# Four-layer residual graph network as one raw Bass kernel: five engine streams in a software pipeline over 32 graphs, with split fp32r matmuls and hand-placed semaphores

A Trainium2 kernel in raw Bass, reviewed for correctness before it was run.

## The reference

~~~python
import numpy as np
import jax
import jax.numpy as jnp
def _softmax(x, axis=-1):
    return jax.nn.softmax(x, axis=axis)
def _gelu(x):
    return jax.nn.gelu(x, approximate=True)
def _silu(x):
    return jax.nn.silu(x)
def _sigmoid(x):
    return jax.nn.sigmoid(x)
def _layernorm(x, axis=-1, eps=1e-05):
    m = jnp.mean(x, axis=axis, keepdims=True)
    v = jnp.var(x, axis=axis, keepdims=True)
    return (x - m) / jnp.sqrt(v + eps)
def _scatter_add(tgt, idx, src, axis=0):
    return tgt.at[idx].add(src)
def _segment_sum(src, seg, n):
    return jax.ops.segment_sum(src, seg, n)
kernel_name = 'mk_adj_resnorm_d4_adj_r2_e26872'
def setup_inputs(seed: int=0):
    np.random.seed(seed)
    _w = jnp.asarray
    def _rec_inputs():
        import jax
        import jax.numpy as jnp
        _gk = jax.random.key(seed)
        x = 7.22e-05 + 1 * jax.random.normal(jax.random.fold_in(_gk, 1), (32, 256, 256), jnp.float32)
        _a = jax.random.bernoulli(jax.random.fold_in(_gk, 2), 0.015625, (32, 256, 256))
        _a = jnp.logical_or(_a, jnp.swapaxes(_a, -1, -2))
        _a = jnp.logical_or(_a, jnp.eye(256, dtype=bool))
        _af = _a.astype(jnp.float32)
        _af = _af * jax.random.uniform(jax.random.fold_in(_gk, 3), (32, 256, 256), jnp.float32, 0.05, 1)
        adj = _af
        return (x, adj)
    x, adj = _rec_inputs()
    def _L0_gnn_setup():
        import jax, jax.numpy as jnp
        import numpy as np
        B, N, D_IN, D_OUT = (4, 2048, 256, 256)
        key = jax.random.key(seed)
        k1, k2, k3, k4 = jax.random.split(key, 4)
        x = jax.random.normal(k1, (B, N, D_IN), dtype=jnp.float32)
        A_shape = jax.random.uniform(k2, (B, N, N), dtype=jnp.float32)
        w = jax.random.normal(k3, (D_IN, D_OUT), dtype=jnp.float32)
        a = jax.random.normal(k4, (D_OUT,), dtype=jnp.float32)
        return {'x': x, 'A_shape': A_shape, 'w': w, 'a': a}
    _L0_gnn_all = _L0_gnn_setup()
    _L0_gnn_in = {k: v for k, v in _L0_gnn_all.items() if k in ('w', 'a')}
    del _L0_gnn_all
    def _L1_gnn_setup():
        import jax, jax.numpy as jnp
        import numpy as np
        B, N, F_IN, F_HID, F_OUT = (32, 512, 256, 256, 256)
        def _gcn_layer(x, adj, W, b):
            support = jnp.einsum('bnf,fh->bnh', x, W)
            return jnp.einsum('bnm,bmh->bnh', adj, support) + b
        key = jax.random.key(seed)
        ks = jax.random.split(key, 8)
        def xavier(k, fan_in, fan_out):
            bound = float(np.sqrt(6.0 / (fan_in + fan_out)))
            return jax.random.uniform(k, (fan_in, fan_out), jnp.float32, -bound, bound)
        return {'batch_graph': jax.random.normal(ks[0], (B, N, F_IN), jnp.float32), 'adj': jax.random.uniform(ks[1], (B, N, N), jnp.float32), 'W1': xavier(ks[2], F_IN, F_HID), 'b1': jnp.zeros((F_HID,), jnp.float32), 'W2': xavier(ks[3], F_HID, F_HID), 'b2': jnp.zeros((F_HID,), jnp.float32), 'W3': xavier(ks[4], F_HID, F_OUT), 'b3': jnp.zeros((F_OUT,), jnp.float32)}
    _L1_gnn_all = _L1_gnn_setup()
    _L1_gnn_in = {k: v for k, v in _L1_gnn_all.items() if k in ('W1', 'b1', 'W2', 'b2', 'W3', 'b3')}
    del _L1_gnn_all
    def _L2_gnn_setup():
        import jax, jax.numpy as jnp
        import numpy as np
        B, N, DIN, DOUT = (8, 1024, 256, 256)
        EDGE_P = 0.01
        def _gcn_norm(adj):
            A = (adj != 0).astype(adj.dtype)
            eye = jnp.eye(A.shape[-1], dtype=A.dtype)
            A = jnp.maximum(A, eye)
            deg = A.sum(axis=-1)
            dinv = jnp.where(deg > 0, jax.lax.rsqrt(deg), 0.0)
            return dinv[..., :, None] * A * dinv[..., None, :]
        key = jax.random.key(seed)
        k1, k2, k3, k4 = jax.random.split(key, 4)
        inputs = jax.random.normal(k1, (B, N, DIN), dtype=jnp.float32)
        adj = (jax.random.uniform(k2, (B, N, N)) < EDGE_P).astype(jnp.float32)
        W = jax.random.normal(k3, (DIN, DOUT), dtype=jnp.float32) / np.sqrt(DIN)
        b = jax.random.normal(k4, (DOUT,), dtype=jnp.float32) * 0.01
        return {'inputs': inputs, 'adj': adj, 'W': W, 'b': b}
    _L2_gnn_all = _L2_gnn_setup()
    _L2_gnn_in = {k: v for k, v in _L2_gnn_all.items() if k in ('W', 'b')}
    del _L2_gnn_all
    def _L3_gnn_setup():
        import jax, jax.numpy as jnp
        import numpy as np
        EPS = 1e-06
        key = jax.random.key(seed)
        k1, k2, k3 = jax.random.split(key, 3)
        B, N, F, O = (8, 2048, 256, 256)
        x = jax.random.normal(k1, (B, N, F), dtype=jnp.float32)
        adj = jax.random.uniform(k2, (B, N, N), dtype=jnp.float32)
        W = jax.random.normal(k3, (O, 2 * F), dtype=jnp.float32) * (1.0 / np.sqrt(2 * F))
        return {'x': x, 'adj': adj, 'W': W}
    _L3_gnn_all = _L3_gnn_setup()
    _L3_gnn_in = {k: v for k, v in _L3_gnn_all.items() if k in ('W',)}
    del _L3_gnn_all
    return {'x': x, 'adj': adj, 'L0_gnn_w': _L0_gnn_in['w'], 'L0_gnn_a': _L0_gnn_in['a'], 'L1_gnn_W1': _L1_gnn_in['W1'], 'L1_gnn_b1': _L1_gnn_in['b1'], 'L1_gnn_W2': _L1_gnn_in['W2'], 'L1_gnn_b2': _L1_gnn_in['b2'], 'L1_gnn_W3': _L1_gnn_in['W3'], 'L1_gnn_b3': _L1_gnn_in['b3'], 'L2_gnn_W': _L2_gnn_in['W'], 'L2_gnn_b': _L2_gnn_in['b'], 'L3_gnn_W': _L3_gnn_in['W']}
def reference(x, adj, L0_gnn_w, L0_gnn_a, L1_gnn_W1, L1_gnn_b1, L1_gnn_W2, L1_gnn_b2, L1_gnn_W3, L1_gnn_b3, L2_gnn_W, L2_gnn_b, L3_gnn_W):
    import jax
    import jax.numpy as jnp
    def _L0_gnn_ref(x, A_shape, w, a):
        import jax, jax.numpy as jnp
        import numpy as np
        B, N, D_IN, D_OUT = (4, 2048, 256, 256)
        y = x @ w
        s = y @ a
        A = s[..., :, None] + s[..., None, :]
        A = jnp.tanh(A / 8.0) * 8.0
        A = jnp.where(A >= 0, A, 0.1 * A)
        A = jnp.exp(A) * A_shape
        A = A / jnp.sum(A, axis=-1, keepdims=True)
        A = A * jnp.sum(A_shape, axis=-1, keepdims=True)
        out = A @ x @ w
        return out
    def _L1_gnn_ref(batch_graph, adj, W1, b1, W2, b2, W3, b3):
        import jax, jax.numpy as jnp
        import numpy as np
        B, N, F_IN, F_HID, F_OUT = (32, 512, 256, 256, 256)
        def _gcn_layer(x, adj, W, b):
            support = jnp.einsum('bnf,fh->bnh', x, W)
            return jnp.einsum('bnm,bmh->bnh', adj, support) + b
        x = jax.nn.relu(_gcn_layer(batch_graph, adj, W1, b1))
        x = jax.nn.relu(_gcn_layer(x, adj, W2, b2))
        out = _gcn_layer(x, adj, W3, b3)
        return out
    def _L2_gnn_ref(inputs, adj, W, b):
        import jax, jax.numpy as jnp
        import numpy as np
        B, N, DIN, DOUT = (8, 1024, 256, 256)
        EDGE_P = 0.01
        def _gcn_norm(adj):
            A = (adj != 0).astype(adj.dtype)
            eye = jnp.eye(A.shape[-1], dtype=A.dtype)
            A = jnp.maximum(A, eye)
            deg = A.sum(axis=-1)
            dinv = jnp.where(deg > 0, jax.lax.rsqrt(deg), 0.0)
            return dinv[..., :, None] * A * dinv[..., None, :]
        norm = _gcn_norm(adj)
        h = jnp.einsum('bnf,fo->bno', inputs, W)
        agg = jnp.einsum('bnm,bmo->bno', norm, h)
        return jnp.tanh(agg + b)
    def _L3_gnn_ref(x, adj, W):
        import jax, jax.numpy as jnp
        import numpy as np
        EPS = 1e-06
        deg = jnp.sum(adj, axis=-1, keepdims=True)
        agg = jnp.einsum('bij,bjf->bif', adj, x) / jnp.maximum(deg, EPS)
        cat = jnp.concatenate([x, agg], axis=2)
        out = jnp.einsum('bnf,of->bno', cat, W)
        return jax.nn.relu(out)
    x = _layernorm(x + _L0_gnn_ref(x, adj, L0_gnn_w, L0_gnn_a), axis=-1)
    x = _layernorm(x + _L1_gnn_ref(x, adj, L1_gnn_W1, L1_gnn_b1, L1_gnn_W2, L1_gnn_b2, L1_gnn_W3, L1_gnn_b3), axis=-1)
    x = _layernorm(x + _L2_gnn_ref(x, adj, L2_gnn_W, L2_gnn_b), axis=-1)
    x = _layernorm(x + _L3_gnn_ref(x, adj, L3_gnn_W), axis=-1)
    return x
_drawn_inputs = setup_inputs
def setup_inputs(seed=0):
    import zlib
    import numpy as np
    out = dict(_drawn_inputs(seed))
    spreads = {'L1_gnn_b1': (0.0, 0.1), 'L1_gnn_b2': (0.0, 0.48), 'L1_gnn_b3': (0.0, 0.8)}
    factors = {'L2_gnn_b': 8.0}
    for name, (base, spread) in spreads.items():
        noise = np.random.default_rng([zlib.crc32(name.encode()), seed]).standard_normal(out[name].shape)
        drawn = base * np.exp(spread * noise) if base else spread * noise
        out[name] = jnp.asarray(drawn.astype(out[name].dtype))
    for name, factor in factors.items():
        out[name] = (out[name] * factor).astype(out[name].dtype)
    return out
~~~

## The kernel

A first version; none has passed the check yet.

The kernel runs four graph layers, each with a residual add and a layer norm, on 32 graphs of 256 nodes. Up to five consecutive graphs are in flight, one pipeline stage apart. Each matmul operand except `linkT` and `ones_r` is split into an fp32r high part and remainder, so three fast passes for a product of two split operands come close to fp32 accuracy. TensorE, ScalarE, VectorE and GpSimd each run the same `step` over a four-slot input ring, with counting semaphores that carry one increment per graph. GpSimd takes the remainders that need no PSUM, the residual-plus-bias sum and the small norm arithmetic.

~~~python
from contextlib import ExitStack
import concourse.bass as bass
from concourse import mybir
P = 128
F32 = mybir.dt.float32
F32R = mybir.dt.float32r
ALU = mybir.AluOpType
ACT = mybir.ActivationFunctionType
LN_EPS = 1e-5
DEG_EPS = 1e-6
RING = 4
def exists(g):
    return not isinstance(g, int) or g >= 0
def resnorm_gnn_stack(nc, x, adj, w0, a0, w1, b1, w2, b2, w3, b3, wg, bg, wc, out):
    G, N, F = x.shape
    NT = N // P
    assert NT == 2 and F == N
    QUADS = G // RING
    with ExitStack() as ctx:
        def sb(name, shape, dt=F32):
            return ctx.enter_context(nc.sbuf_tensor(name, [P, *shape], dt))
        def split(name, width=F):
            return sb(name + "_hi", [NT, width], F32R), sb(name + "_lo", [NT, width], F32R)
        def sem(name):
            return ctx.enter_context(nc.semaphore(name))
        eye = sb("eye", [NT, N])
        ident = eye[:, 0, 0:P]
        ones = sb("ones", [2])
        ones_r = sb("ones_r", [2], F32R)
        zero2 = sb("zero2", [NT])
        eps2 = sb("eps2", [NT])
        minus_half2 = sb("minus_half2", [NT])
        wait_pad = sb("wait_pad", [1])
        w0_raw = sb("w0_raw", [NT, F + 2])
        wa_col = sb("wa_col", [NT])
        raws = {n: sb(n + "_raw", [NT, F]) for n in ("w1", "w2", "w3", "wg")}
        wc_raw = sb("wc_raw", [NT, 2 * F])
        junk = sb("junk", [F])
        a_rows = sb("a_rows", [F])
        b3_rows = sb("b3_rows", [NT, F])
        bg_rows = sb("bg_rows", [NT, F])
        b1_col = sb("b1_col", [NT])
        b2_col = sb("b2_col", [NT])
        W0 = split("w0", F + 2)
        W1, W2, W3, WG = split("w1"), split("w2"), split("w3"), split("wg")
        WS, WN = split("w_self"), split("w_neigh")
        x_in = [sb(f"x_in{k}", [NT, F]) for k in range(RING)]
        adj_in = [sb(f"adj_in{k}", [NT, N]) for k in range(RING)]
        adjT = [split(f"adjT{k}", N) for k in range(RING)]
        linkT = [sb(f"linkT{k}", [NT, N], F32R) for k in range(RING)]
        rowsum = [sb(f"rowsum{k}", [NT]) for k in range(RING)]
        inv_deg = [sb(f"inv_deg{k}", [NT]) for k in range(RING)]
        adjT_full = [sb(f"adjT_full{k}", [NT, N]) for k in range(2)]
        xT, x1T, x2T, x3T = split("xT"), split("x1T"), split("x2T"), split("x3T")
        y = sb("y_hi", [NT, F + 2], F32R), sb("y_lo", [NT, F], F32R)
        s_col = sb("s_col", [NT])
        gate = sb("gate", [NT, N])
        gate_leaky = sb("gate_leaky", [NT, N])
        unused = sb("unused", [NT, N])
        eT_full = sb("eT_full", [NT, N])
        eT = split("eT", N)
        inv_esum = sb("inv_esum", [NT])
        ratio = sb("ratio", [NT])
        sup1, sup2, sup3 = split("sup1"), split("sup2"), split("sup3")
        h1T_full, h2T_full = sb("h1T_full", [NT, N]), sb("h2T_full", [NT, N])
        h1T, h2T = split("h1T", N), split("h2T", N)
        deg = sb("deg", [NT])
        dinv = [sb(f"dinv{k}", [NT]) for k in range(2)]
        msg = split("msg")
        agg = sb("agg", [NT, F])
        z = split("z")
        u_self = sb("u_self", [NT, F])
        pre_relu = sb("pre_relu", [NT, F])
        deg_floor = sb("deg_floor", [NT])
        res = [sb(f"res{n}", [NT, F]) for n in range(4)]
        x1 = sb("x1", [NT, F])
        x1_b3 = sb("x1_b3", [NT, F])
        x2 = [sb(f"x2_{k}", [NT, F]) for k in range(2)]
        x3 = [sb(f"x3_{k}", [NT, F]) for k in range(2)]
        x4 = [sb(f"x4_{k}", [NT, F]) for k in range(2)]
        stats = [sb(f"stats{n}", [NT, 6]) for n in range(4)]
        mean_var = [sb(f"mean_var{n}", [NT, 2]) for n in range(4)]
        var_eps = [sb(f"var_eps{n}", [NT]) for n in range(4)]
        neg_mean = [sb(f"neg_mean{n}", [NT]) for n in range(4)]
        rstd = [sb(f"rstd{n}", [NT]) for n in range(4)]
        shift = [sb(f"shift{n}", [NT]) for n in range(4)]
        BANK = 512
        psX = ctx.enter_context(nc.psum_tensor("psX", [P, 2, BANK], F32))
        psB = ctx.enter_context(nc.psum_tensor("psB", [P, 2, BANK], F32))
        psA, psC, psD, psU = (ctx.enter_context(nc.psum_tensor(n, [P, NT, F], F32)) for n in ("psA", "psC", "psD", "psU"))
        s_bcast = psX[:, 0, 0:N]
        in_sem = [sem(f"loaded{k}") for k in range(RING)]
        out_sem = [sem(f"stored{k}") for k in range(2)]
        w_sem, consts_sem, setup_w_sem, setup_hi_sem, setup_lo_sem, setup_pe_sem, wa_sem = (
            sem(n) for n in ("weights_loaded", "consts_ready", "w0_widened", "weights_hi", "weights_lo",
                             "wc_turned", "wa_ready"))
        eye_sem = sem("eye_cleared")
        (xT_mm, adjT_mm, y_mm, s_mm, Ay_mm, x1T_mm, sup1_mm, h1_mm, sup2_mm, h2_mm, sup3_mm, o3_mm, deg_mm,
         x2T_mm, msg_mm, agg_mm, x3T_mm, z_mm, u_mm, v_mm) = (sem(n) for n in (
            "xT_mm", "adjT_mm", "y_mm", "s_mm", "Ay_mm", "x1T_mm", "sup1_mm", "h1_mm", "sup2_mm", "h2_mm",
            "sup3_mm", "o3_mm", "deg_mm", "x2T_mm", "msg_mm", "agg_mm", "x3T_mm", "z_mm", "u_mm", "v_mm"))
        (xT_hi, adjT_ok, rowsum_ok, y_hi, gate_tanh, gate_ok, x1_ok, x1T_hi, sup1_hi, h1_full,
         sup2_hi, h2_full, sup3_hi, x2_ok, x2T_hi, msg_hi, agg_tanh, x3_ok, x3T_hi, z_hi, u_ok, x4_ok) = (
            sem(n) for n in ("xT_hi", "adjT_ok", "rowsum_ok", "y_hi", "gate_tanh", "gate_ok",
                             "x1_ok", "x1T_hi", "sup1_hi", "h1_full", "sup2_hi", "h2_full", "sup3_hi", "x2_ok",
                             "x2T_hi", "msg_hi", "agg_tanh", "x3_ok", "x3T_hi", "z_hi", "u_ok", "x4_ok"))
        (xT_lo, link_ok, adj_hi, gate_leaky_ok, s_ok, e_full, e_hi, esum_ok, ratio_ok, x1T_lo, sup1_lo, h1_hi, sup2_lo,
         h2_hi, sup3_lo, deg_ok, x2T_lo, msg_lo, agg_scaled, x3T_lo, z_lo, floor_ok, inv_deg_ok, v_ok) = (
            sem(n) for n in ("xT_lo", "link_ok", "adj_hi", "gate_leaky_ok", "s_ok", "e_full", "e_hi", "esum_ok", "ratio_ok",
                             "x1T_lo", "sup1_lo", "h1_hi", "sup2_lo", "h2_hi", "sup3_lo", "deg_ok", "x2T_lo",
                             "msg_lo", "agg_scaled", "x3T_lo", "z_lo", "floor_ok", "inv_deg_ok", "v_ok"))
        res_ok = [sem(f"res_ok{n}") for n in range(4)]
        stats_ok = [sem(f"stats_ok{n}") for n in range(4)]
        mv_ok = [sem(f"mean_var_ok{n}") for n in range(4)]
        adj_lo, e_lo, h1_lo, h2_lo, x1_b3_ok, dinv_ok = (
            sem(n) for n in ("adj_lo", "e_lo", "h1_lo", "h2_lo", "x1_b3_ok", "dinv_ok"))
        var_ok = [sem(f"var_ok{n}") for n in range(4)]
        rstd_ok = [sem(f"rstd_ok{n}") for n in range(4)]
        shift_ok = [sem(f"shift_ok{n}") for n in range(4)]
        N_WLOADS = 12
        N_CONSTS = 8
        block = ctx.enter_context(nc.Block())
        def steps(eng, step):
            for k in range(RING):
                step(k, 0, k)
            with eng.Fori(1, QUADS) as q:
                for k in range(RING):
                    step(q * RING + k, q, k)
            for k in range(RING):
                step(G + k, QUADS, k)
        def live(g):
            return not isinstance(g, int) or 0 <= g < G
        @block.sync
        def _(sp):
            def load(q, k):
                sp.dma_start(x_in[k][:], x_q[q, k]).then_inc(in_sem[k], 16)
                sp.dma_start(adj_in[k][:], adj_q[q, k]).then_inc(in_sem[k], 16)
            x_q = x.rearrange("(q k) (t p) f -> q k p t f", k=RING, p=P)
            adj_q = adj.rearrange("(q k) (t p) f -> q k p t f", k=RING, p=P)
            def rows(v):
                return v.rearrange("(a f) -> a f", a=1).broadcast_to([P, F])
            def cols(v):
                return v.rearrange("(t p) -> p t", p=P)
            load(0, 0)
            sp.dma_start(w0_raw[:, :, 0:F], w0.rearrange("(t p) h -> p t h", p=P)).then_inc(w_sem, 16)
            sp.dma_start(a_rows[:], rows(a0)).then_inc(w_sem, 16)
            for n, w in (("w1", w1), ("w2", w2), ("w3", w3), ("wg", wg)):
                sp.dma_start(raws[n][:], w.rearrange("(t p) h -> p t h", p=P)).then_inc(w_sem, 16)
            sp.dma_start(wc_raw[:], wc.rearrange("(t p) f -> p t f", p=P)).then_inc(w_sem, 16)
            with nc.allow_non_contiguous_dma(reason="two short columns, once"):
                sp.dma_start(b1_col[:], cols(b1)).then_inc(w_sem, 16)
                sp.dma_start(b2_col[:], cols(b2)).then_inc(w_sem, 16)
            sp.dma_start(b3_rows[:, 0, :], rows(b3)).then_inc(w_sem, 16)
            sp.dma_start(b3_rows[:, 1, :], rows(b3)).then_inc(w_sem, 16)
            sp.dma_start(bg_rows[:, 0, :], rows(bg)).then_inc(w_sem, 16)
            sp.dma_start(bg_rows[:, 1, :], rows(bg)).then_inc(w_sem, 16)
            for k in range(1, RING):
                load(0, k)
            with sp.Fori(1, QUADS) as q:
                for k in range(RING):
                    g = q * RING + k - RING
                    sp.wait_ge(adjT_mm, g + 1)
                    sp.wait_ge(rowsum_ok, g + 1)
                    sp.wait_ge(res_ok[0], g + 1)
                    load(q, k)
        @block.tensor
        def _(pe):
            def turn(dst, src, done):
                for rt in range(NT):
                    for ct in range(NT):
                        mm = pe.transpose(dst[:, ct, rt * P:(rt + 1) * P], src[:, rt, ct * P:(ct + 1) * P], ident)
                mm.then_inc(done, 1)
            def product(dst, left, right, done, widths=(F, F)):
                passes = [(l, r) for l in range(len(left)) for r in range(len(right)) if l + r < 2]
                for rt in range(NT):
                    n = 0
                    for ct in range(NT):
                        for l, r in passes:
                            w = widths[r]
                            mm = pe.matmul(dst[:, rt, 0:w], left[l][:, ct, rt * P:(rt + 1) * P],
                                           right[r][:, ct, 0:w], start=(n == 0), stop=(n == NT * len(passes) - 1),
                                           skip_group_check=True)
                            n += 1
                mm.then_inc(done, 1)
            def step(t, q, k):
                if live(t):
                    g, slot = t, k
                    pe.wait_ge(in_sem[slot], 32 * q + 32)
                    if exists(g - 1):
                        pe.wait_ge(gate_tanh, g)
                    turn(psX[:, 0, :].rearrange("p (t n) -> p t n", t=NT), x_in[slot], xT_mm)
                    if exists(g - 4):
                        pe.wait_ge(x2T_lo, g - 3)
                    turn(psA, adj_in[slot], adjT_mm)
                if live(t - 4):
                    g = t - 4
                    if live(g + 1):
                        pe.wait_ge(deg_ok, g + 2)
                    product(psU, x3T, WS, u_mm)
                if live(t - 3):
                    g = t - 3
                    pe.wait_ge(x2_ok, g + 1)
                    if live(g + 3):
                        pe.wait_ge(adjT_ok, g + 4)
                    turn(psA, x2[(k + 1) % 2], x2T_mm)
                if live(t - 2):
                    g = t - 2
                    pe.wait_ge(sup2_lo, g + 1)
                    product(psC, sup2, adjT[(k + 2) % RING], h2_mm)
                if live(t - 3):
                    g = t - 3
                    pe.wait_ge(x2T_lo, g + 1)
                    if exists(g - 1):
                        pe.wait_ge(z_lo, g)
                    product(psD, x2T, WG, msg_mm)
                if live(t - 1):
                    g = t - 1
                    pe.wait_ge(x1_ok, g + 1)
                    turn(psB[:, 0, :].rearrange("p (t n) -> p t n", t=NT), x1, x1T_mm)
                if live(t):
                    g = t
                    pe.wait_ge(xT_lo, g + 1)
                    product(psX, xT, W0, y_mm, (F + 2, F + 2))
                if live(t - 1):
                    g = t - 1
                    pe.wait_ge(x1T_lo, g + 1)
                    product(psB[:, 1, :].rearrange("p (t n) -> p t n", t=NT), x1T, W1, sup1_mm)
                if live(t - 3):
                    g = t - 3
                    pe.wait_ge(msg_lo, g + 1)
                    product(psD, (linkT[(k + 1) % RING],), msg, agg_mm)
                if live(t):
                    g = t
                    pe.wait_ge(s_ok, g + 1)
                    for rt in range(NT):
                        mm = pe.transpose(s_bcast[:, rt * P:(rt + 1) * P],
                                          s_col[:, rt:rt + 1].broadcast_to([P, P]), ident)
                    mm.then_inc(s_mm, 1)
                if live(t - 2):
                    g = t - 2
                    pe.wait_ge(h2_hi, g + 1)
                    pe.wait_ge(h2_lo, g + 1)
                    product(psC, h2T, W3, sup3_mm)
                if live(t - 4):
                    g = t - 4
                    pe.wait_ge(z_lo, g + 1)
                    pe.wait_ge(u_ok, g + 1)
                    product(psU, adjT[k], z, v_mm)
                if live(t - 1):
                    g = t - 1
                    pe.wait_ge(sup1_lo, g + 1)
                    pe.wait_ge(adj_hi, g + 1)
                    pe.wait_ge(adj_lo, g + 1)
                    product(psB[:, 0, :].rearrange("p (t n) -> p t n", t=NT), sup1, adjT[(k + 3) % RING], h1_mm)
                if live(t - 2):
                    g = t - 2
                    pe.wait_ge(sup3_lo, g + 1)
                    product(psC, adjT[(k + 2) % RING], sup3, o3_mm)
                if live(t):
                    g = t
                    pe.wait_ge(e_hi, g + 1)
                    pe.wait_ge(e_lo, g + 1)
                    if exists(g - 1):
                        pe.wait_ge(h1_full, g)
                    product(psB, eT, y, Ay_mm, (F + 2, F))
                if live(t - 2):
                    g = t - 2
                    pe.wait_ge(link_ok, g + 1)
                    if exists(g - 2):
                        pe.wait_ge(v_ok, g - 1)
                    for rt in range(NT):
                        for ct in range(NT):
                            mm = pe.matmul(psU[:, rt, 0:2], linkT[(k + 2) % RING][:, ct, rt * P:(rt + 1) * P],
                                           ones_r[:], start=(ct == 0), stop=(ct == NT - 1), skip_group_check=True)
                    mm.then_inc(deg_mm, 1)
                if live(t - 3):
                    g = t - 3
                    pe.wait_ge(x3_ok, g + 1)
                    turn(psD, x3[(k + 1) % 2], x3T_mm)
                if live(t - 1):
                    g = t - 1
                    pe.wait_ge(h1_hi, g + 1)
                    pe.wait_ge(h1_lo, g + 1)
                    if exists(g - 1):
                        pe.wait_ge(res_ok[1], g)
                    product(psC, h1T, W2, sup2_mm)
                if live(t - 3):
                    g = t - 3
                    pe.wait_ge(x3T_lo, g + 1)
                    product(psD, x3T, WN, z_mm)
            pe.wait_ge(w_sem, 16 * (N_WLOADS + 1))
            pe.wait_ge(consts_sem, N_CONSTS)
            turn(psC, wc_raw[:, :, 0:F], setup_pe_sem)
            turn(psD, wc_raw[:, :, F:2 * F], setup_pe_sem)
            pe.wait_ge(setup_lo_sem, 7)
            steps(pe, step)
        @block.scalar
        def _(act):
            def copy(dst, src, done):
                act.activation(dst, src, ACT.Identity).then_inc(done, 1)
            def apply_norm(n, dst, g, done):
                act.wait_ge(shift_ok[n], g + 1)
                for rt in range(NT):
                    ins = act.activation(dst[:, rt, :], res[n][:, rt, :], ACT.Identity, bias=shift[n][:, rt:rt + 1],
                                         scale=rstd[n][:, rt:rt + 1])
                ins.then_inc(done, 1)
            def step(t, q, k):
                if live(t):
                    g = t
                    act.wait_ge(xT_mm, g + 1)
                    copy(xT[0][:], psX[:, 0, :].rearrange("p (t n) -> p t n", t=NT), xT_hi)
                    act.wait_ge(adjT_mm, g + 1)
                    if exists(g - 2):
                        act.wait_ge(adj_lo, g - 1)
                    copy(adjT_full[k % 2][:], psA[:], adjT_ok)
                if live(t - 4):
                    g = t - 4
                    act.wait_ge(z_mm, g + 1)
                    copy(z[0][:], psD[:], z_hi)
                if live(t - 1):
                    apply_norm(0, x1, t - 1, x1_ok)
                if live(t - 4):
                    g = t - 4
                    act.wait_ge(u_mm, g + 1)
                    copy(u_self[:], psU[:], u_ok)
                if live(t - 3):
                    g = t - 3
                    act.wait_ge(x2T_mm, g + 1)
                    copy(x2T[0][:], psA[:], x2T_hi)
                if live(t - 2):
                    g = t - 2
                    act.wait_ge(h2_mm, g + 1)
                    for ht in range(NT):
                        ins = act.activation(h2T_full[:, ht, :], psC[:, ht, :], ACT.Relu, bias=b2_col[:, ht:ht + 1])
                    ins.then_inc(h2_full, 1)
                if live(t):
                    g = t
                    act.wait_ge(in_sem[k], 32 * q + 32)
                    if exists(g - 4):
                        act.wait_ge(inv_deg_ok, g - 3)
                    for rt in range(NT):
                        ins = act.activation(unused[:, rt, :], adj_in[k][:, rt, :], ACT.Identity,
                                             accum_out=rowsum[k][:, rt:rt + 1])
                    ins.then_inc(rowsum_ok, 1)
                if live(t - 3):
                    g = t - 3
                    act.wait_ge(msg_mm, g + 1)
                    act.wait_ge(dinv_ok, g + 1)
                    for rt in range(NT):
                        ins = act.activation(msg[0][:, rt, :], psD[:, rt, :], ACT.Identity,
                                             scale=dinv[(k + 1) % 2][:, rt:rt + 1])
                    ins.then_inc(msg_hi, 1)
                if live(t - 1):
                    g = t - 1
                    act.wait_ge(x1T_mm, g + 1)
                    copy(x1T[0][:], psB[:, 0, :].rearrange("p (t n) -> p t n", t=NT), x1T_hi)
                if live(t):
                    g = t
                    act.wait_ge(y_mm, g + 1)
                    copy(y[0][:, :, 0:F], psX[:, :, 0:F], y_hi)
                if live(t - 1):
                    g = t - 1
                    act.wait_ge(sup1_mm, g + 1)
                    copy(sup1[0][:], psB[:, 1, :].rearrange("p (t n) -> p t n", t=NT), sup1_hi)
                if live(t):
                    g = t
                    act.wait_ge(s_mm, g + 1)
                    for rt in range(NT):
                        ins = act.activation(gate[:, rt, :], s_bcast, ACT.Tanh, bias=s_col[:, rt:rt + 1])
                    ins.then_inc(gate_tanh, 1)
                if live(t - 3):
                    g = t - 3
                    act.wait_ge(agg_scaled, g + 1)
                    act.activation(agg[:], agg[:], ACT.Tanh).then_inc(agg_tanh, 1)
                if live(t):
                    g = t
                    act.wait_ge(gate_leaky_ok, g + 1)
                    act.activation(gate[:], gate_leaky[:], ACT.Exp, scale=8.0).then_inc(gate_ok, 1)
                if live(t - 2):
                    g = t - 2
                    act.wait_ge(sup3_mm, g + 1)
                    copy(sup3[0][:], psC[:], sup3_hi)
                if live(t - 1):
                    g = t - 1
                    act.wait_ge(h1_mm, g + 1)
                    for ht in range(NT):
                        ins = act.activation(h1T_full[:, ht, :], psB[:, 0, ht * N:(ht + 1) * N], ACT.Relu,
                                             bias=b1_col[:, ht:ht + 1])
                    ins.then_inc(h1_full, 1)
                if live(t - 3):
                    apply_norm(2, x3[(k + 1) % 2], t - 3, x3_ok)
                if live(t - 4):
                    g = t - 4
                    if exists(g - 2):
                        act.wait_ge(out_sem[k % 2], 8 * (g + 2) - 16 - 8 * (k % 2))
                    apply_norm(3, x4[k % 2], g, x4_ok)
                if live(t - 3):
                    g = t - 3
                    act.wait_ge(x3T_mm, g + 1)
                    copy(x3T[0][:], psD[:], x3T_hi)
                if live(t - 2):
                    apply_norm(1, x2[k % 2], t - 2, x2_ok)
                if live(t - 1):
                    g = t - 1
                    act.wait_ge(sup2_mm, g + 1)
                    copy(sup2[0][:], psC[:], sup2_hi)
                if live(t - 4):
                    g = t - 4
                    act.wait_ge(x4_ok, g + 1)
                    act.dma_start(out_q[q - 1, k], x4[k % 2][:]).then_inc(out_sem[k % 2], 16)
            out_q = out.rearrange("(q k) (t p) f -> q k p t f", k=RING, p=P)
            act.wait_ge(setup_w_sem, 1)
            copy(W0[0][:], w0_raw[:], setup_hi_sem)
            for n, w in (("w1", W1), ("w2", W2), ("w3", W3), ("wg", WG)):
                copy(w[0][:], raws[n][:], setup_hi_sem)
            act.wait_ge(setup_pe_sem, 2)
            copy(WS[0][:], psC[:], setup_hi_sem)
            copy(WN[0][:], psD[:], setup_hi_sem)
            steps(act, step)
            for s in out_sem:
                act.wait_ge(s, 16 * G // 2)
        @block.vector
        def _(dve):
            def rest(dst, full, hi, done):
                dve.tensor_tensor(dst, full, hi.bitcast(F32), ALU.subtract).then_inc(done, 1)
            def norm_stats(n, g):
                dve.wait_ge(res_ok[n], g + 1)
                for rt in range(NT):
                    ins = dve.bn_stats(stats[n][:, rt, :], res[n][:, rt, :])
                ins.then_inc(stats_ok[n], 1)
            def norm_mean_var(n, g):
                dve.wait_ge(stats_ok[n], g + 1)
                dve.memset(wait_pad[:], 0.0)
                for rt in range(NT):
                    ins = dve.bn_aggr(mean_var[n][:, rt, :], stats[n][:, rt, :])
                ins.then_inc(mv_ok[n], 1)
            def step(t, q, k):
                if live(t):
                    g = t
                    dve.wait_ge(xT_hi, g + 1)
                    rest(xT[1][:], psX[:, 0, :].rearrange("p (t n) -> p t n", t=NT), xT[0][:], xT_lo)
                if live(t - 4):
                    g = t - 4
                    dve.wait_ge(z_hi, g + 1)
                    rest(z[1][:], psD[:], z[0][:], z_lo)
                if live(t):
                    g = t
                    dve.wait_ge(adjT_ok, g + 1)
                    dve.scalar_tensor_tensor(out=linkT[k][:], in0=adjT_full[k % 2][:], scalar=0.0, in1=eye[:],
                                             op0=ALU.not_equal, op1=ALU.max).then_inc(link_ok, 1)
                if live(t - 1):
                    g = t - 1
                    dve.wait_ge(rowsum_ok, g + 1)
                    dve.tensor_scalar(deg_floor[:], rowsum[(k + 3) % RING][:], DEG_EPS, None,
                                      ALU.max).then_inc(floor_ok, 1)
                if live(t - 3):
                    g = t - 3
                    dve.wait_ge(x2T_hi, g + 1)
                    rest(x2T[1][:], psA[:], x2T[0][:], x2T_lo)
                if live(t - 1):
                    g = t - 1
                    dve.wait_ge(floor_ok, g + 1)
                    dve.reciprocal(inv_deg[(k + 3) % RING][:], deg_floor[:]).then_inc(inv_deg_ok, 1)
                if live(t - 2):
                    g = t - 2
                    dve.wait_ge(h2_full, g + 1)
                    dve.tensor_copy(h2T[0][:], h2T_full[:]).then_inc(h2_hi, 1)
                if live(t - 3):
                    g = t - 3
                    dve.wait_ge(msg_hi, g + 1)
                    for rt in range(NT):
                        ins = dve.scalar_tensor_tensor(
                            out=msg[1][:, rt, :], in0=psD[:, rt, :], scalar=dinv[(k + 1) % 2][:, rt:rt + 1],
                            in1=msg[0][:, rt, :].bitcast(F32), op0=ALU.mult, op1=ALU.subtract)
                    ins.then_inc(msg_lo, 1)
                if live(t - 1):
                    g = t - 1
                    dve.wait_ge(x1T_hi, g + 1)
                    rest(x1T[1][:], psB[:, 0, :].rearrange("p (t n) -> p t n", t=NT), x1T[0][:], x1T_lo)
                if live(t):
                    g = t
                    dve.wait_ge(y_hi, g + 1)
                    dve.tensor_scalar(s_col[:].rearrange("p (t c) -> p t c", c=1), psX[:, :, F:F + 1], 0.125, None,
                                      ALU.mult)
                    dve.tensor_tensor(y[1][:], psX[:, :, 0:F], y[0][:, :, 0:F].bitcast(F32),
                                      ALU.subtract).then_inc(s_ok, 1)
                if live(t - 1):
                    g = t - 1
                    dve.wait_ge(sup1_hi, g + 1)
                    rest(sup1[1][:], psB[:, 1, :].rearrange("p (t n) -> p t n", t=NT), sup1[0][:], sup1_lo)
                if live(t - 3):
                    g = t - 3
                    dve.wait_ge(agg_mm, g + 1)
                    for rt in range(NT):
                        ins = dve.scalar_tensor_tensor(
                            out=agg[:, rt, :], in0=psD[:, rt, :], scalar=dinv[(k + 1) % 2][:, rt:rt + 1],
                            in1=bg_rows[:, rt, :], op0=ALU.mult, op1=ALU.add)
                    ins.then_inc(agg_scaled, 1)
                if live(t):
                    g = t
                    dve.wait_ge(gate_tanh, g + 1)
                    dve.scalar_tensor_tensor(out=gate_leaky[:], in0=gate[:], scalar=0.1, in1=gate[:],
                                             op0=ALU.mult, op1=ALU.max).then_inc(gate_leaky_ok, 1)
                if live(t - 2):
                    g = t - 2
                    dve.wait_ge(sup3_hi, g + 1)
                    rest(sup3[1][:], psC[:], sup3[0][:], sup3_lo)
                if live(t):
                    g = t
                    dve.wait_ge(gate_ok, g + 1)
                    dve.tensor_tensor(eT_full[:], gate[:], adjT_full[k % 2][:], ALU.mult).then_inc(e_full, 1)
                    dve.wait_ge(e_full, g + 1)
                    dve.tensor_copy(eT[0][:], eT_full[:]).then_inc(e_hi, 1)
                if live(t - 3):
                    norm_stats(2, t - 3)
                if live(t - 4):
                    g = t - 4
                    dve.wait_ge(v_mm, g + 1)
                    dve.wait_ge(u_ok, g + 1)
                    for rt in range(NT):
                        ins = dve.scalar_tensor_tensor(
                            out=pre_relu[:, rt, :], in0=psU[:, rt, :], scalar=inv_deg[k][:, rt:rt + 1],
                            in1=u_self[:, rt, :], op0=ALU.mult, op1=ALU.add)
                    ins.then_inc(v_ok, 1)
                if live(t - 3):
                    norm_mean_var(2, t - 3)
                if live(t - 4):
                    g = t - 4
                    dve.wait_ge(v_ok, g + 1)
                    dve.scalar_tensor_tensor(out=res[3][:], in0=pre_relu[:], scalar=0.0, in1=x3[k % 2][:],
                                             op0=ALU.max, op1=ALU.add).then_inc(res_ok[3], 1)
                if live(t - 1):
                    g = t - 1
                    dve.wait_ge(h1_full, g + 1)
                    dve.tensor_copy(h1T[0][:], h1T_full[:]).then_inc(h1_hi, 1)
                if live(t - 4):
                    norm_stats(3, t - 4)
                if live(t):
                    g = t
                    dve.tensor_copy(adjT[k][0][:], adjT_full[k % 2][:]).then_inc(adj_hi, 1)
                if live(t - 4):
                    norm_mean_var(3, t - 4)
                if live(t - 2):
                    g = t - 2
                    dve.wait_ge(o3_mm, g + 1)
                    dve.wait_ge(x1_b3_ok, g + 1)
                    dve.tensor_tensor(res[1][:], psC[:], x1_b3[:], ALU.add).then_inc(res_ok[1], 1)
                    norm_stats(1, g)
                if live(t):
                    g = t
                    dve.wait_ge(Ay_mm, g + 1)
                    dve.reciprocal(inv_esum[:].rearrange("p (t c) -> p t c", c=1),
                                   psB[:, :, F:F + 1]).then_inc(esum_ok, 1)
                if live(t - 2):
                    g = t - 2
                    norm_mean_var(1, g)
                if live(t):
                    g = t
                    dve.wait_ge(esum_ok, g + 1)
                    dve.tensor_tensor(ratio[:], inv_esum[:], rowsum[k][:], ALU.mult).then_inc(ratio_ok, 1)
                if live(t - 2):
                    g = t - 2
                    dve.wait_ge(deg_mm, g + 1)
                    dve.tensor_copy(deg[:].rearrange("p (t c) -> p t c", c=1), psU[:, :, 0:1]).then_inc(deg_ok, 1)
                if live(t):
                    g = t
                    dve.wait_ge(ratio_ok, g + 1)
                    for rt in range(NT):
                        ins = dve.scalar_tensor_tensor(
                            out=res[0][:, rt, :], in0=psB[:, rt, 0:F], scalar=ratio[:, rt:rt + 1],
                            in1=x_in[k][:, rt, :], op0=ALU.mult, op1=ALU.add)
                    ins.then_inc(res_ok[0], 1)
                if live(t - 3):
                    g = t - 3
                    dve.wait_ge(x3T_hi, g + 1)
                    rest(x3T[1][:], psD[:], x3T[0][:], x3T_lo)
                if live(t):
                    norm_stats(0, t)
                if live(t - 1):
                    g = t - 1
                    dve.wait_ge(sup2_hi, g + 1)
                    rest(sup2[1][:], psC[:], sup2[0][:], sup2_lo)
                if live(t):
                    norm_mean_var(0, t)
            dve.memset(ones[:], 1.0).then_inc(consts_sem, 1)
            dve.memset(zero2[:], 0.0).then_inc(consts_sem, 1)
            dve.memset(eps2[:], LN_EPS).then_inc(consts_sem, 1)
            dve.memset(minus_half2[:], -0.5).then_inc(consts_sem, 1)
            dve.wait_ge(consts_sem, 5)
            dve.tensor_copy(ones_r[:], ones[:]).then_inc(consts_sem, 1)
            for rt in range(NT):
                dve.tensor_copy(y[0][:, rt, F:F + 2], ones[:]).then_inc(consts_sem, 1)
            dve.wait_ge(w_sem, 16 * (N_WLOADS + 1))
            for ct in range(NT):
                if ct:
                    dve.wait_ge(wa_sem, ct)
                dve.tensor_tensor_reduce(junk[:], w0_raw[:, ct, 0:F], a_rows[:], 1.0, 0.0, ALU.mult, ALU.add,
                                         wa_col[:, ct:ct + 1]).then_inc(wa_sem, 1)
            dve.wait_ge(wa_sem, NT)
            for c in range(2):
                ins = dve.tensor_copy(w0_raw[:, :, F + c:F + c + 1], wa_col[:].rearrange("p (t c) -> p t c", c=1))
            ins.then_inc(setup_w_sem, 1)
            dve.wait_ge(setup_w_sem, 1)
            for n, (w, full) in enumerate(((W0, w0_raw), (W1, raws["w1"]), (W2, raws["w2"]), (W3, raws["w3"]),
                                           (WG, raws["wg"]), (WS, psC), (WN, psD))):
                dve.wait_ge(setup_hi_sem, n + 1)
                rest(w[1][:], full[:], w[0][:], setup_lo_sem)
            steps(dve, step)
        @block.gpsimd
        def _(pool):
            def norm_scale(n, g):
                pool.wait_ge(mv_ok[n], g + 1)
                pool.tensor_tensor(var_eps[n][:], mean_var[n][:, :, 1], eps2[:], ALU.add)
                pool.tensor_tensor(neg_mean[n][:], zero2[:], mean_var[n][:, :, 0],
                                   ALU.subtract).then_inc(var_ok[n], 1)
                pool.wait_ge(var_ok[n], g + 1)
                if exists(g - 1):
                    pool.wait_ge(applied[n], g)
                pool.tensor_tensor(rstd[n][:], var_eps[n][:], minus_half2[:], ALU.pow).then_inc(rstd_ok[n], 1)
                pool.wait_ge(rstd_ok[n], g + 1)
                pool.tensor_tensor(shift[n][:], neg_mean[n][:], rstd[n][:], ALU.mult).then_inc(shift_ok[n], 1)
            applied = [x1_ok, x2_ok, x3_ok, x4_ok]
            def rest(dst, full, hi, done):
                pool.tensor_tensor(dst, full, hi.bitcast(F32), ALU.subtract).then_inc(done, 1)
            def step(t, q, k):
                if live(t - 1):
                    g = t - 1
                    pool.wait_ge(adj_hi, g + 1)
                    rest(adjT[(k + 3) % RING][1][:], adjT_full[(k + 1) % 2][:], adjT[(k + 3) % RING][0][:], adj_lo)
                    pool.wait_ge(x1_ok, g + 1)
                    if exists(g - 1):
                        pool.wait_ge(res_ok[1], g)
                    pool.tensor_tensor(x1_b3[:], x1[:], b3_rows[:], ALU.add).then_inc(x1_b3_ok, 1)
                if live(t - 2):
                    g = t - 2
                    pool.wait_ge(h2_hi, g + 1)
                    rest(h2T[1][:], h2T_full[:], h2T[0][:], h2_lo)
                if live(t - 3):
                    g = t - 3
                    pool.wait_ge(agg_tanh, g + 1)
                    pool.tensor_tensor(res[2][:], agg[:], x2[(k + 1) % 2][:], ALU.add).then_inc(res_ok[2], 1)
                if live(t):
                    g = t
                    pool.wait_ge(e_hi, g + 1)
                    rest(eT[1][:], eT_full[:], eT[0][:], e_lo)
                if live(t - 3):
                    norm_scale(2, t - 3)
                if live(t - 1):
                    g = t - 1
                    pool.wait_ge(h1_hi, g + 1)
                    rest(h1T[1][:], h1T_full[:], h1T[0][:], h1_lo)
                if live(t - 4):
                    norm_scale(3, t - 4)
                if live(t - 2):
                    g = t - 2
                    norm_scale(1, g)
                    pool.wait_ge(deg_ok, g + 1)
                    pool.tensor_tensor(dinv[k % 2][:], deg[:], minus_half2[:], ALU.pow).then_inc(dinv_ok, 1)
                if live(t):
                    norm_scale(0, t)
            pool.memset(eye[:], 0.0).then_inc(eye_sem, 1)
            pool.wait_ge(eye_sem, 1)
            pool.affine_select(out=eye[:], in_=eye[:], compare_op=ALU.not_equal, fill=1.0, base=0,
                               pattern=[[P, NT], [-1, N]], channel_multiplier=1).then_inc(consts_sem, 1)
            pool.wait_ge(consts_sem, N_CONSTS)
            steps(pool, step)
_INS = ['x', 'adj', 'L0_gnn_w', 'L0_gnn_a', 'L1_gnn_W1', 'L1_gnn_b1', 'L1_gnn_W2', 'L1_gnn_b2', 'L1_gnn_W3',
        'L1_gnn_b3', 'L2_gnn_W', 'L2_gnn_b', 'L3_gnn_W']
def kernel(**inputs):
    import numpy as _np
    import concourse.bacc as _bacc
    from concourse import mybir as _mybir
    from concourse.bass_utils import run_bass_kernel_spmd as _run
    nc = _bacc.Bacc("TRN2", target_bir_lowering=False, num_devices=1)
    arrays, args = {}, []
    for name in _INS:
        a = _np.ascontiguousarray(inputs[name])
        arrays[f"in_{name}_dram"] = a
        args.append(nc.dram_tensor(f"in_{name}_dram", a.shape, _mybir.dt.from_np(a.dtype), kind="ExternalInput").ap())
    args.append(nc.dram_tensor("out_0_dram", inputs['x'].shape, _mybir.dt.float32, kind="ExternalOutput").ap())
    resnorm_gnn_stack(nc, *args)
    r = _run(nc, [arrays], core_ids=[0])
    return r.results[0]["out_0_dram"]
~~~

## The check

The check is the build for the chip, then a run in the instruction-level simulator with its race detector on. The run must end, and the outputs must be finite and agree with the reference within bounds. The ways it can end:

A. it passes
B. a data race: two accesses to the same memory (SBUF, PSUM or DRAM) that nothing orders, a PSUM bank conflict among them
C. a semaphore race: a wait that different increments can meet, or an increment or clear that is not ordered with a wait and can change what the wait sees
D. deadlock or hang: instructions wait on each other for ever, whether the build finds the cycle, the simulator stops, or the run times out
E. NaN or inf turns up in an output or on the way
F. wrong values: finite, but they differ from the reference by more than the check allows
G. a read of memory that was never written or still holds another tile's data, or an access out of bounds
H. the build refuses the kernel: no space, an operand or instruction that the hardware rules do not allow, or a check of the builder such as low-precision accumulation
I. the chip stops the program with an error

## The review, before the run

**Space and counts.** SBUF comes to about 190 KiB per partition, against roughly 208 KiB usable. PSUM is psX 2 + psB 2 + four single banks = 8, exactly full. About 110 semaphores are used. Thirteen weight loads match `16 * (N_WLOADS + 1)`. `consts_sem` reaches 5 (four VectorE memsets, one `affine_select`), then 8. `in_sem` gains 32 per quad. `out_sem` before x4 of g=2 is 32-16 = 16, one earlier store. All agree.

**PSUM.**
- psX: `gate_tanh` of t-1 precedes the next x transpose. Safe.
- psA: `x2T_lo` and `adjT_ok` alternate its two uses. Safe.
- psB: `x1_ok`, `x1T_lo`, `sup1_lo` and `h1_full` order every overwrite. Safe.
- psC: `sup2_lo`, `h2_hi`/`h2_lo`, `sup3_lo` and `res_ok[1]` cover the four uses. No race.
- psD: `z_lo`, `msg_lo`, `x3_ok`, `x3T_lo`. Safe.
- psU: `deg_ok`, `u_ok` and `v_ok`. At t=35 the `deg_ok` wait disappears, but `x3T_lo` of 31 follows VectorE's `v_ok` wait for 30. Safe.
- Groups within a bank run one after another. The PSUM page of the Trainium skill says `first_mm` clears bits, not data, so the second row tile keeps the first one's sums.

**SBUF reuse.** `adjT[k]` is rewritten after VectorE's `v_mm` wait. `adjT_full` waits `adj_lo` of g-2. `linkT` is rewritten after `agg_mm`. `rowsum` waits `inv_deg_ok`. x2, x3, x4 and `dinv` alternate by parity; the reads of x2, x3 and `dinv` are ordered through the norm chain, and x4 waits `out_sem`. `mean_var[3]` at t=35 is ordered through ScalarE's x4 of 30.

**Numerics and layout.** `eye` is one where n = p + 128t. The ones columns of `y[0]` survive, because ScalarE writes only `0:F`. Tanh of (s_i+s_j)/8, the leaky max and Exp with scale 8 match the reference.

**Least trusted: the GpSimd wait before `x1_b3`.** `x1_b3` is a single buffer. GpSimd writes it for graph t-1 in step t, while VectorE reads it for graph t-2 in the same step t. The guard is, with g = t-1:

`if exists(g - 1): pool.wait_ge(res_ok[1], g)`

This demands `res_ok[1]` of graph t-2, which VectorE produces in step t after `dve.wait_ge(o3_mm, g + 1)`. Working back from there for graph t-2:
- o3 waits `sup3_lo`, which needs `sup3_hi`, which needs `sup3_mm`.
- The sup3 product waits `pe.wait_ge(h2_lo, g + 1)`.
- `h2_lo` of graph t-2 comes only from GpSimd's `live(t - 2)` block, `rest(h2T[1][:], h2T_full[:], h2T[0][:], h2_lo)`. That block stands after the blocked wait in the same step.

The first occurrence is t=2, with real values. GpSimd has g=1 and waits `res_ok[1] >= 1`, with the count at 0. In step 1 the guard was skipped, because g-1 = -1. TensorE finishes h2 of graph 0, VectorE posts `h2_hi`, and TensorE stops at `h2_lo >= 1` with the count at 0. ScalarE runs on through `gate_ok` of graph 2 and stops at `sup3_mm >= 1`. VectorE stops at `sup3_hi >= 1`. SP stops in its loop at `res_ok[0] >= 3`, having seen 2. No other instruction increments `res_ok[1]` or `h2_lo`, so no timing breaks the cycle.

VectorE closes a second loop: `norm_stats(2, t - 3)` needs `res_ok[2]` from a GpSimd line also behind the wait, and it precedes `res[1]` in VectorE's order. The debugging-hangs page of the Trainium skill lists an unsatisfiable set of waits as a kernel-level hang, which is this case.

Steps 0 and 1 complete, and no unordered pair shows up before the stop. The residual risk is a build refusal of an operand form, such as `ALU.pow` on GpSimd or the broadcast transpose operand.

A 2%, B 3%, C 1%, D 86%, E 1%, F 1%, G 1%, H 4%, I 1%.

Forecast: D

## The result

The version deadlocked.

~~~text
DeadlockException: Deadlock detected!
simulate(): machine quiescent with 52 timeline(s) still parked — deadlock:
  core 0 I-1907: parked on SemWait { wait: SyncWait { sync_type: semaphore, id: 124, ant_name: Some("sup3_mm"), wait_mode: sem_ge_imm, wait_value: Some(1), wait_reg: None }, receive_overhead_ns: 8 }
  core 0 I-1909: parked on DeviceAcquire { device: Engine { engine: Activation, component: WAIT_STAGE }, role: OTHER, parts: DeviceParts { mask: 65535, mode: 0 } }
  core 0 I-1910: parked on DeviceAcquire { device: Engine { engine: Activation, component: WAIT_STAGE }, role: OTHER, parts: DeviceParts { mask: 65535, mode: 0 } }
  core 0 I-1912: parked on DeviceAcquire { device: Engine { engine: Activation, component: WAIT_STAGE }, role: OTHER, parts: DeviceParts { mask: 65535, mode: 0 } }
  core 0 I-1913: parked on DeviceAcquire { device: Engine { engine: Activation, component: WAIT_STAGE }, role: OTHER, parts: DeviceParts { mask: 65535, mode: 0 } }
  core 0 I-1915: parked on DeviceAcquire { device: Engine { engine: Activation, component: WAIT_STAGE }, role: OTHER, parts: DeviceParts { mask: 65535, mode: 0 } }
  core 0 I-1917: parked on DeviceAcquire { device: Engine { engine: Activation, component: WAIT_STAGE }, role: OTHER, parts: DeviceParts { mask: 65535, mode: 0 } }
  core 0 I-1919: parked on DeviceAcquire { device: Engine { engine: Activation, component: WAIT_STAGE }, role: OTHER, parts: DeviceParts { mask: 65535, mode: 0 } }
  core 0 I-2490: parked on SemWait { wait: SyncWait { sync_type: semaphore, id: 146, ant_name: Some("sup3_hi"), wait_mode: sem_ge_imm, wait_value: Some(1), wait_reg: None }, receive_overhead_ns: 7 }
  core 0 I-2492: parked on DeviceAcquire { device: Engine { engine: DVE, component: WAIT_STAGE }, role: OTHER, parts: DeviceParts { mask: 65535, mode: 0 } }
  core 0 I-2494: parked on DeviceAcquire { device: Engine { engine: DVE, component: WAIT_STAGE }, role: OTHER, parts: DeviceParts { mask: 65535, mode: 0 } }
  core 0 I-2496: parked on DeviceAcquire { device: Engine { engine: DVE, component: WAIT_STAGE }, role: OTHER, parts: DeviceParts { mask: 65535, mode: 0 } }
  core 0 I-2497: parked on DeviceAcquire { device: Engine { engine: DVE, component: WAIT_STAGE }, role: OTHER, parts: DeviceParts { mask: 65535, mode: 0 } }
  core 0 I-2499: parked on DeviceAcquire { device: Engine { engine: DVE, component: WAIT_STAGE }, role: OTHER, parts: DeviceParts { mask: 65535, mode: 0 } }
[cut]
~~~

## The repair

A later version passed the same check. Against the failing version:

~~~diff
--- before.py
+++ after.py
@@ -74,7 +74,7 @@
         deg_floor = sb("deg_floor", [NT])
         res = [sb(f"res{n}", [NT, F]) for n in range(4)]
         x1 = sb("x1", [NT, F])
-        x1_b3 = sb("x1_b3", [NT, F])
+        x1_b3 = [sb(f"x1_b3_{k}", [NT, F]) for k in range(2)]
         x2 = [sb(f"x2_{k}", [NT, F]) for k in range(2)]
         x3 = [sb(f"x3_{k}", [NT, F]) for k in range(2)]
         x4 = [sb(f"x4_{k}", [NT, F]) for k in range(2)]
@@ -544,7 +544,7 @@
                     g = t - 2
                     dve.wait_ge(o3_mm, g + 1)
                     dve.wait_ge(x1_b3_ok, g + 1)
-                    dve.tensor_tensor(res[1][:], psC[:], x1_b3[:], ALU.add).then_inc(res_ok[1], 1)
+                    dve.tensor_tensor(res[1][:], psC[:], x1_b3[k % 2][:], ALU.add).then_inc(res_ok[1], 1)
                     norm_stats(1, g)
                 if live(t):
                     g = t
@@ -628,9 +628,9 @@
                     pool.wait_ge(adj_hi, g + 1)
                     rest(adjT[(k + 3) % RING][1][:], adjT_full[(k + 1) % 2][:], adjT[(k + 3) % RING][0][:], adj_lo)
                     pool.wait_ge(x1_ok, g + 1)
-                    if exists(g - 1):
-                        pool.wait_ge(res_ok[1], g)
-                    pool.tensor_tensor(x1_b3[:], x1[:], b3_rows[:], ALU.add).then_inc(x1_b3_ok, 1)
+                    if exists(g - 2):
+                        pool.wait_ge(res_ok[1], g - 1)
+                    pool.tensor_tensor(x1_b3[(k + 1) % 2][:], x1[:], b3_rows[:], ALU.add).then_inc(x1_b3_ok, 1)
                 if live(t - 2):
                     g = t - 2
                     pool.wait_ge(h2_hi, g + 1)
~~~

## Which parts matter

Each of these was run through the same check:

- only the part of the repair at lines 547 to 547 (from `dve.tensor_tensor(res[1][:], psC[:], x1_b3[:], ALU.add).then_inc(res_o`) of the failing version: was refused by the build ("AssertionError: tensor_tensor partition size mismatch: AP[0] has 128 partitions, AP[2] has 2 partitions /   line 422, in resnorm_gnn_stack: @block.vector /   line 608, in _: steps(dve, step)")
- only the part of the repair at lines 631 to 633 (from `if exists(g - 1):`) of the failing version: was refused by the build ("AssertionError: tensor_tensor partition size mismatch: AP[0] has 2 partitions, AP[1] has 128 partitions /   line 609, in resnorm_gnn_stack: @block.gpsimd /   line 666, in _: steps(pool, step)")
- the repair without its part at lines 77 to 77 (from `x1_b3 = sb("x1_b3", [NT, F])`) of the failing version: was refused by the build ("AssertionError: tensor_tensor partition size mismatch: AP[0] has 128 partitions, AP[2] has 2 partitions /   line 422, in resnorm_gnn_stack: @block.vector /   line 608, in _: steps(dve, step)")

## Why

**The fault.** `x1_b3` is one buffer, and its reuse guard on GpSimd asks for an event that needs a later GpSimd instruction of the same step. With g = t-1, the failing version reads:

`if exists(g - 1): pool.wait_ge(res_ok[1], g)`

So in step t GpSimd waits until VectorE has produced `res[1]` for graph t-2.

**Code order.** In the GpSimd `step`, this guard stands in the `live(t - 1)` block. The `live(t - 2)` block comes after it, with `rest(h2T[1][:], h2T_full[:], h2T[0][:], h2_lo)`, the only increment of `h2_lo`. The awaited `res_ok[1]` for graph t-2 is made in the same step t:

- VectorE increments it after `dve.wait_ge(o3_mm, g + 1)`.
- TensorE's o3 product waits for `sup3_lo`. That needs `sup3_hi` from ScalarE, which waits for `sup3_mm`.
- TensorE's sup3 product waits for `h2_hi` and then `h2_lo` of graph t-2.

`h2_lo` lies behind the guard, so the cycle is closed whatever the timing.

**First occurrence.** In step 0 the block is not live. In step 1, g = 0 and the guard is skipped, since g-1 = -1. In step 2, g = 1 and GpSimd waits for `res_ok[1]` to reach 1 while it is 0. TensorE has made h2 of graph 0, and by the code it then stops at `h2_lo` ≥ 1.

**The message.** ScalarE is parked on `sup3_mm` with wait value 1, and VectorE on `sup3_hi` with wait value 1. Both waits are written g+1, so g = 0, which is the `live(t - 2)` block at t = 2. The entries on `WAIT_STAGE` of Activation and DVE are instructions queued behind those two. The output is cut, so the parked waits of TensorE and GpSimd do not appear in it; they follow from the code.

**The repair.** It makes `x1_b3` a pair of buffers and delays the guard by one graph:

- `pool.wait_ge(res_ok[1], g - 1)` in step t now asks for `res[1]` of graph t-3. VectorE produces that in step t-1, and its `h2_lo` was posted by GpSimd in step t-1. At t = 2 the guard is skipped, because g-2 = -1.
- The writer uses `(k + 1) % 2` for graph t-1 and the reader `k % 2` for graph t-2, so each graph's slot follows its own parity. A slot is rewritten for g only after the reader of g-2 has counted.

This removes the cycle and keeps the ordering, so it is a cure. The later version passed.

**The parts.** All three hunks belong together, but the partial runs do not test the deadlock. Each stopped in the build: indexing the single tensor with an integer left 2 partitions, and the message names that mismatch.

Three variants were not run. Two buffers with the old guard would, by the code, still deadlock. One buffer with the later guard would let GpSimd overwrite graph t-2's value before posting the `h2_lo` that its reader depends on. Moving the `h2_lo` block ahead of the guard would break the cycle at t = 2. From t = 3 another remains: VectorE's `norm_stats(2, t - 3)` precedes `res[1]` and needs `res_ok[2]`, which GpSimd also makes behind the guard.

## On a chip

By the code the same waits would hold the engines for ever on a chip, since nothing else increments `h2_lo` or `res_ok[1]`. The Trainium skill's "Debugging Trainium Hangs" page names an unsatisfiable set of semaphore waits as a cause of kernel-level hangs. No chip run is shown.

## The review in hindsight

The review was right, in both letter and cause. The deciding step was to take the one-buffer guard, `pool.wait_ge(res_ok[1], g)`, and walk back from `res_ok[1]` to its producers until the walk reached `h2_lo`. It then checked that the only increment of `h2_lo` stands below the guard in GpSimd's own order. It also worked out the first trip with values. Its stops for ScalarE at `sup3_mm >= 1` and VectorE at `sup3_hi >= 1` are the two semaphore waits in the part of the tool's message that is shown.

One imprecision: "VectorE closes a second loop" is true only from t = 3, since `norm_stats(2, t - 3)` is not live at t = 2. That loop took no part in this stop. It matters for a repair, because posting `h2_lo` earlier would not have been enough by the code.

## What to carry to other kernels

When a buffer is protected by a "consumer is done" wait, follow that event back through every engine and check that no link needs an instruction placed after the wait in the waiter's own stream. In a software pipeline, compare the step in which the awaited event is produced with the step of the wait. If producer and reader of neighbouring graphs meet in the same step, one buffer may not be enough; here two slots by parity and a guard one graph later passed. Work the first trip on which the guard is active with real counts, since earlier trips skip it.
